# A change to a kernel

A Trainium2 kernel in raw Bass. Each change is traced through the code before it is run; then its result is given, and at the end why.

## The inputs

The reference program's inputs, by name, type and shape:

~~~text
x: float32 [1, 256, 512]
ctx_512: float32 [1, 4096, 128]
L0_xattn_Wq: float32 [2048, 512]
L0_xattn_w_kc_q: float32 [16, 128, 384]
L0_xattn_w_kc_kv: float32 [16, 128, 128]
L0_xattn_W_qr: float32 [16, 384, 64]
L0_xattn_W_kr: float32 [16, 128, 64]
L0_xattn_Wo: float32 [512, 2048]
L0_attn_Wqa: float32 [512, 128]
L0_attn_Wqb: float32 [128, 1536]
L0_attn_Wkva: float32 [512, 192]
L0_attn_Wkvb: float32 [128, 1024]
L0_attn_Wo: float32 [512, 512]
L0_ffn_router_w: float32 [32, 512]
L0_ffn_e_bias: float32 [32]
L0_ffn_W_gate: float32 [32, 512, 256]
L0_ffn_W_up: float32 [32, 512, 256]
L0_ffn_W_down: float32 [32, 256, 512]
L0_ffn_shared_gate: float32 [512, 512]
L0_ffn_shared_up: float32 [512, 512]
L0_ffn_shared_down: float32 [512, 512]
~~~

## The kernel

This version passes the check below. Parts that the changes do not touch are left out, as marked.

~~~python
from contextlib import ExitStack
import numpy as np
import concourse.bass as bass
from concourse import mybir
F32 = mybir.dt.float32
BF16 = mybir.dt.bfloat16
ACT = mybir.ActivationFunctionType
ALU = mybir.AluOpType
AX = mybir.AxisListType
P = 128
T = 256
TT = T // P
D = 512
DC = D // P
L = 4096
LT = L // P
H = 16
NPAIR = H // 2
K = 128
CQ = 384
R = 64
GROUP = 4
SLOTS = 2 * LT // GROUP
HALF = SLOTS // 2
VW = 2 * K + 1
NH2 = 16
PE2, NOPE = 64, 32
QW = PE2 + NOPE
V2 = 32
E = 32
FI = 256
FC = FI // P
CAP = 10
SLOT = 32
GE = P // SLOT
NG = E // GE
W_GU = DC * 2 * FI
W_EXP = W_GU + FC * D
RING = 11
RING_LOW = 8
QK_BUFS, SM_BUFS = 4, 5
SH_EARLY = 2
XPW = E * CAP + SLOT - CAP
ROUTE_GROUPS, TOP_GROUPS, TOP_EXPERTS, ROUTE_SCALE = 8, 3, 4, 2.5
NEG = -3.0e38
EPS = 1e-5
C_ID, C_MASK, C_EARLY, C_ONES, C_IOTA, C_COS, C_SIN = 0, 128, 512, 640, 768, 784, 1040
C_END = 1296
W_PAIR = DC * 2 * K + (CQ // P) * 2 * K + (CQ // P) * 2 * R
def aux_plan():
    keys = [("k", c) for c in range(8)]
    maxima = [("m", c, j, st) for c in range(8) for j in range(2) for st in range(TT)]
    plan = [[] for _ in range(SLOTS)]
    for s in range(8):
        plan[s] = [keys.pop(0)] + [maxima.pop(0) for _ in range(2 if s else 0)]
    for s in range(8, 14):
        plan[s] = [maxima.pop(0) for _ in range(3)]
    plan[14] = [("t", 0), ("t", 1)]
    n = 0
    for s in range(SLOTS):
        for i, step in enumerate(plan[s]):
            plan[s][i] = (n, step)
            n += 1
    return plan, n
PLAN, AUX = aux_plan()
LAST_KEY = max(n for s in PLAN for n, step in s if step[0] == "k")
LAST_MAX = max(n for s in PLAN for n, step in s if step[0] == "m")
def before_loop():
    pieces = []
    for h in range(H + 1):
        if h < H:
            pieces += [("hk", h, c) for c in range(DC)] + [("b", h)]
        if h:
            pieces.append(("e", h - 1))
    steps = [("x", n, step) for slot in PLAN for n, step in slot]
    order, pieces = pieces[:ROPE_AFTER], pieces[ROPE_AFTER:]
    for n in range(4):
        order += [("rope", n)] + pieces[:PER_ROPE]
        pieces = pieces[PER_ROPE:]
    while pieces:
        order.append(pieces.pop(0))
        if len(steps) > 2:
            order.append(steps.pop(0))
    return order + steps
ROPE_AFTER, PER_ROPE = 18, 8
BEFORE = before_loop()
PAIR_BUFS = 6
def wait(eng, sem, value):
    if isinstance(value, int) and value <= 0:
        return
    eng.wait_ge(sem, value)
def wait_apart(eng, sem, value, passed):
    if not isinstance(value, int):
        eng.wait_ge(sem, value)
        eng.sem_inc(passed, 1)
    else:
        wait(eng, sem, value)
def layer(nc, a, out, stage=3):
    with ExitStack() as ctx:
        def sb(name, shape, dt=F32):
            return ctx.enter_context(nc.sbuf_tensor(name, shape, dt))
        def ps(name, cols):
            return ctx.enter_context(nc.psum_tensor(name, [P, cols], F32))
        def sem(name):
            return ctx.enter_context(nc.semaphore(name))
        top = [0]
        arena = sb("arena", [P, 53100])
        def cut(cols, at=None):
            o = top[0] if at is None else at
            if at is None:
                top[0] += cols
            return arena[:, o:o + cols]
        vx = cut(LT * VW // 2).bitcast(BF16).rearrange("p (t w) -> p t w", w=VW)
        kt_hi = cut(L // 2).bitcast(BF16)
# ... lines 115 to 125 left out
        q_at = top[0]
        q1_all = cut(H * T // 2).bitcast(BF16).rearrange("p (h s) -> p h s", h=H)
        q2_all = cut(H * T // 2).bitcast(BF16).rearrange("p (h s) -> p h s", h=H)
        r_at = top[0]
# ... lines 130 to 136 left out
        w_at = top[0]
        wkr_hi = cut(512).bitcast(BF16)
        wkr_lo = cut(512).bitcast(BF16)
        wkr_now = cut(128).bitcast(BF16).rearrange("p (b n) -> p b n", b=2)
        q_max = cut(256).bitcast(BF16).rearrange("p (j s) -> p j s", j=2)
        q1 = cut(256).bitcast(BF16).rearrange("p (j s) -> p j s", j=2)
        q2 = cut(256).bitcast(BF16).rearrange("p (j s) -> p j s", j=2)
        ident_b = cut(64).bitcast(BF16)
        bn = cut(16)
        mv = cut(8)
        maxes = cut(32).rearrange("p (j s c) -> p (j s) c", j=2, s=TT)
        mx4 = cut(4)
        negm = cut(2).bitcast(BF16)
        rsum = cut(2)
        ctx_in = arena[:, k1_at:k1_at + L].rearrange("p (t d) -> p t d", t=LT)
# ... lines 152 to 200 left out
        psO = [ps(f"psO{i}", 512) for i in range(2)]
        psA = [ps(f"psA{i}", 512) for i in range(2)]
        psE = [psS[0][:, 0:512], psS[0][:, 512:1024]]
        psF = [psS[1][:, 0:512], psS[1][:, 512:1024]]
# ... lines 205 to 207 left out
        ld_wkv, ld_wo1 = sem("ld_wkv"), sem("ld_wo1")
        dve_step, act_step = sem("dve_step"), sem("act_step")
        ident_done = sem("ident_done")
        ln_var, ln_std, ln_xn, ln_tr, ln_T = (sem(n) for n in ("ln_var", "ln_std", "ln_xn", "ln_tr", "ln_T"))
        rot_done, kr_done, vhi_done, vlo_done, krT_done, kthi_done, ktlo_done = (
            sem(n) for n in ("rot_done", "kr_done", "vhi_done", "vlo_done", "krT_done", "kthi_done", "ktlo_done"))
        ones_done, wkr_split = sem("ones_done"), sem("wkr_split")
        b_mm, b_copied, qhk_mm, qhk_copied, q_mm, qhi_done, qlo_done = (
            sem(n) for n in ("b_mm", "b_copied", "qhk_mm", "qhk_copied", "q_mm", "qhi_done", "qlo_done"))
        s_scores, s_phi, s_pf, s_plo, s_pv, s_out = (
            sem(n) for n in ("s_scores", "s_phi", "s_pf", "s_plo", "s_pv", "s_out"))
        s_aux, s_khi, s_free, s_negm, s_mx, s_rsum = (sem(n) for n in ("s_aux", "s_khi", "s_free", "s_negm", "s_mx", "s_rsum"))
        k_copied = [sem(f"k_copied{j}") for j in range(2)]
        qmax_copied = sem("qmax_copied")
        ctx_sum, ctx_done = sem("ctx_sum"), sem("ctx_done")
        ct_mm, ct_copied, lat_mm, lat_copied, o1_mm, x1_done = (
            sem(n) for n in ("ct_mm", "ct_copied", "lat_mm", "lat_copied", "o1_mm", "x1_done"))
        stored = sem("stored")
        ld_wa, ld_wo2, ld_qb, ld_kvb, ld_router, ld_bias = (
            sem(n) for n in ("ld_wa", "ld_wo2", "ld_qb", "ld_kvb", "ld_router", "ld_bias"))
        qa_mm, qa_copied, kpe_mm, kpe_done, kpe_spread, qk_copied, v_mm, v_copied = (
            sem(n) for n in ("qa_mm", "qa_copied", "kpe_mm", "kpe_done", "kpe_spread", "qk_copied", "v_mm", "v_copied"))
        q2_mm, q2_done, s2_mm, s2_max, s2_exp, pT_mm, pT_copied, o2_mm, o2_done, o2T_mm, o2T_copied, x2_mm, x2_done = (
            sem(n) for n in ("q2_mm", "q2_done", "s2_mm", "s2_max", "s2_exp", "pT_mm", "pT_copied", "o2_mm", "o2_done",
                             "o2T_mm", "o2T_copied", "x2_mm", "x2_done"))
        ld_shared = [sem(f"ld_shared{i}") for i in range(3)]
# ... lines 234 to 238 left out
        sh_mm, sh_silu, sh_done, gu_mm, gu_silu, hid_done, hT_mm, hT_copied, y_mm, y_copied, comb_mm, x3_done = (
            sem(n) for n in ("sh_mm", "sh_silu", "sh_done", "gu_mm", "gu_silu", "hid_done", "hT_mm", "hT_copied",
                             "y_mm", "y_copied", "comb_mm", "x3_done"))
        sp_passed, pool_passed = sem("sp_passed"), sem("pool_passed")
        block = ctx.enter_context(nc.Block())
        @block.sync
        def _(sp):
# ... lines 246 to 248 left out
                sp.dma_start(w_pair[:, n, :], a["w_pair"][n]).then_inc(ld_pair[n], 16)
            sp.dma_start(ctx_in, a["ctx"]).then_inc(ld_ctx, 16)
            sp.dma_start(rope, a["rope"]).then_inc(ld_rope, 16)
            for n in range(2, NPAIR):
                if n >= PAIR_BUFS:
                    sp.wait_ge(b_mm, 2 * (n - PAIR_BUFS + 1))
                sp.dma_start(w_pair[:, n % PAIR_BUFS, :], a["w_pair"][n]).then_inc(ld_pair[n % PAIR_BUFS], 16)
                if n == 2:
                    sp.dma_start(wkr_in, a["w_kr"]).then_inc(ld_wkr, 16)
            def copy_keys(q):
                for j in range(2):
                    src = slice(R * j, R * j + R)
                    wait_apart(sp, s_free, q * AUX + LAST_KEY + 1, sp_passed)
                    wait_apart(sp, s_scores, (q - 1) * SLOTS + HALF * (j + 1), sp_passed)
                    sp.dma_start(k1[0:R, j, :], k_hi[src, :]).then_inc(k_copied[j], 16)
                    sp.dma_start(k1[R:2 * R, j, :], k_lo[src, :]).then_inc(k_copied[j], 16)
                    sp.dma_start(k2[0:R, j, :], k_hi[src, :]).then_inc(k_copied[j], 16)
                    sp.dma_start(q1[:, j, :], q1_all[:, bass.ds(q * 2 + j, 1), :].rearrange("p a s -> p (a s)")).then_inc(k_copied[j], 16)
                    sp.dma_start(q2[0:R, j, :], q2_all[0:R, bass.ds(q * 2 + j, 1), :].rearrange("p a s -> p (a s)")).then_inc(k_copied[j], 16)
            sp.wait_ge(qhi_done, 2)
            sp.wait_ge(qlo_done, 2)
            copy_keys(0)
            sp.wait_ge(qhi_done, H)
            sp.wait_ge(qlo_done, H)
            sp.dma_start(w_a, a["w_a"]).then_inc(ld_wa, 16)
# ... lines 274 to 276 left out
            sp.dma_start(wo1, a["w_o1"]).then_inc(ld_wo1, 16)
            with sp.Fori(1, NPAIR) as q:
                copy_keys(q)
            sp.wait_ge(s_pv, NPAIR * SLOTS)
            sp.dma_start(w_qb, a["w_qb"]).then_inc(ld_qb, 16)
            sp.dma_start(w_kvb, a["w_kvb"]).then_inc(ld_kvb, 16)
            sp.wait_ge(ctx_done, H)
            sp.dma_start(wo2, a["w_o2"]).then_inc(ld_wo2, 16)
            def load_expert(e, part, done):
                sp.dma_start(ring[e % RING][:, part], a["w_exp"][e][:, part]).then_inc(done[e % RING], 16)
# ... lines 287 to 307 left out
            sp.wait_ge(stored, 16)
        @block.gpsimd
        def _(pool):
            for n in range(4):
                if n == 0:
                    pool.wait_ge(ld_ctx, 16)
                    pool.wait_ge(ld_rope, 16)
                wait(pool, kr_done, n - 1)
                t = slice(8 * n, 8 * n + 8)
                for half in range(2):
                    sin = rope[:, t, 1, 32 * half:32 * half + 32].unsqueeze(3).to_broadcast([P, 8, 32, 2])
                    o = slice(64 * half, 64 * half + 64)
                    i = slice(64 - 64 * half, 128 - 64 * half)
                    nc.gpsimd.tensor_tensor(kr2[:, n % 2, :, o].rearrange("p t (i e) -> p t i e", e=2),
                                            ctx_in[:, t, i].rearrange("p t (i e) -> p t i e", e=2),
                                            sin, ALU.mult).then_inc(rot_done, 1)
            def bring(q):
                wait_apart(pool, s_aux, (q - 1) * AUX + LAST_MAX + 1, pool_passed)
                h = q * 2
                nc.gpsimd.tensor_copy(q_max, q1_all[:, bass.ds(h, 2), :]).then_inc(qmax_copied, 1)
                nc.gpsimd.tensor_copy(wkr_now[:, 0, :], wkr_hi[:, bass.ds(q * P, P)]).then_inc(qmax_copied, 1)
                nc.gpsimd.tensor_copy(wkr_now[:, 1, :], wkr_lo[:, bass.ds(q * P, P)]).then_inc(qmax_copied, 1)
            pool.wait_ge(qhi_done, 2)
            pool.wait_ge(wkr_split, 2)
            bring(0)
            pool.wait_ge(kr_done, 4)
            pool.wait_ge(qmax_copied, 3)
            one2 = float(np.array([0x3F803F80], np.uint32).view(np.float32)[0])
            nc.gpsimd.memset(arena[R:R + 1, k2_at:k2_at + L], one2).then_inc(ones_done, 1)
            pool.wait_ge(ones_done, 1)
            def normalise(h):
                o = ctx_all[:, :, bass.ds(h, 1), :].rearrange("p s a d -> p (s a) d")
                wait_apart(pool, s_rsum, h + 1, pool_passed)
                nc.gpsimd.tensor_tensor(o, raw[:, :, 0:K], raw[:, :, K + 1:VW], ALU.add).then_inc(ctx_sum, 1)
                wait_apart(pool, ctx_sum, h + 1, pool_passed)
                nc.gpsimd.tensor_tensor(o, o, rsum.unsqueeze(2).to_broadcast([P, TT, K]), ALU.mult).then_inc(ctx_done, 1)
            pool.wait_ge(qhi_done, H)
            bring(1)
            normalise(0)
            with pool.Fori(2, NPAIR) as q:
                bring(q)
                normalise(q * 2 - 3)
                normalise(q * 2 - 2)
            for h in range(H - 3, H):
                normalise(h)
            pool.wait_ge(q2_mm, NH2)
            nc.gpsimd.memset(arena[:, q_at:q_at + 2048], 0.0).then_inc(cleared, 1)
            pool.wait_ge(x2_mm, 1)
            nc.gpsimd.memset(xpT[:, :, E * CAP:XPW], 0.0).then_inc(cleared, 1)
        @block.scalar
        def _(act):
            def std(n):
                act.wait_ge(ln_var, n)
                nc.scalar.activation(mv.rearrange("p (s c) -> p s c", c=4)[:, 0:TT, 2], mv.rearrange("p (s c) -> p s c", c=4)[:, 0:TT, 1], ACT.Sqrt).then_inc(ln_std, 1)
                for s in range(TT):
                    act.wait_ge(ln_tr, TT * (n - 1) + s + 1)
                    nc.scalar.copy(xnT[:, :, P * s:P * s + P], psE[s].rearrange("p (c s) -> p c s", c=DC)).then_inc(ln_T, 1)
            std(1)
            def rope_high(n):
                act.wait_ge(kr_done, n + 1)
                nc.scalar.copy(vx[:, 8 * n:8 * n + 8, 0:K], kr[:, n % 2]).then_inc(vhi_done, 1)
                act.wait_ge(krT_done, n + 1)
                nc.scalar.copy(kt_hi[:, 1024 * n:1024 * n + 1024], psS[0][:, :]).then_inc(kthi_done, 1)
                if n == 0:
                    act.wait_ge(ld_wkr, 16)
                    nc.scalar.copy(wkr_hi, wkr_in).then_inc(wkr_split, 1)
            def query(what, h):
                if what == "hk":
                    act.wait_ge(qhk_mm, h + 1)
                    wait(act, q_mm, h - 1)
                    nc.scalar.copy(qhk[:, h % 2, :], psO[h % 2][:, 0:T]).then_inc(qhk_copied, 1)
                elif what == "b":
                    act.wait_ge(b_mm, h + 1)
                    nc.scalar.copy(b_dup[:, h % 2, :].rearrange("p (a r) -> p a r", a=2),
                                   psF[h % 2][:, 0:R].unsqueeze(1).to_broadcast([P, 2, R])).then_inc(b_copied, 1)
                else:
                    act.wait_ge(q_mm, h + 1)
                    nc.scalar.copy(q1_all[:, h, :], psF[h % 2][:, T:2 * T]).then_inc(qhi_done, 1)
            def aux(q, n, step):
                if step[0] == "k":
                    act.wait_ge(s_aux, q * AUX + n + 1)
                    wait(act, k_copied[0], q * 80)
                    wait(act, k_copied[1], q * 80)
                    nc.scalar.copy(k_hi[:, 512 * step[1]:512 * step[1] + 512], psA[n % 2][:, :]).then_inc(s_khi, 1)
                elif step[0] == "t":
                    act.wait_ge(s_aux, q * AUX + n + 1)
                    nc.scalar.copy(q2[R:R + 1, step[1], :], psA[n % 2][R:R + 1, 0:T]).then_inc(s_free, 1)
            def head_out(p, j):
                hd = p * 2 + j
                act.wait_ge(s_pv, hd * HALF + HALF)
                wait(act, ctx_done, hd)
                for st in range(TT):
                    nc.scalar.copy(raw[:, st, :], psO[st][:, 0:VW]).then_inc(s_out, 1)
            def body(p, ahead=True):
                for s in range(SLOTS):
                    t = p * SLOTS + s
                    act.wait_ge(s_scores, t + 1)
                    wait(act, s_pv, t - 1)
                    nc.scalar.activation(p_hi[:, s % 2, :], psS[s % 2][:, :], ACT.Exp).then_inc(s_phi, 1)
                    wait(act, s_plo, t - 1)
                    nc.scalar.activation(p_f[:, s % 2, :], psS[s % 2][:, :], ACT.Exp).then_inc(s_pf, 1)
                    if s == HALF:
                        head_out(p, 0)
                    if s == 0 and not (isinstance(p, int) and p == 0):
                        head_out(p - 1, 1)
                    if ahead:
                        for n, step in PLAN[s]:
                            aux(p + 1, n, step)
            for what, n, *rest in BEFORE:
                if what == "rope":
                    rope_high(n)
                elif what == "x":
                    aux(0, n, *rest)
                elif what != "hk" or rest[0] == DC - 1:
                    query(what, n)
            body(0)
            with act.Fori(1, NPAIR - 1) as p:
                body(p)
            body(NPAIR - 1, ahead=False)
            head_out(NPAIR - 1, 1)
            for h in range(H):
                act.wait_ge(ct_mm, h + 1)
                wait(act, lat_mm, h - 1)
                nc.scalar.copy(ctxT[:, h % 2, :], psS[0][:, 512 * (h % 2):512 * (h % 2) + T]).then_inc(ct_copied, 1)
            std(2)
            act.wait_ge(qa_mm, 1)
            nc.scalar.copy(qa, psA[0][:, 0:T]).then_inc(qa_copied, 1)
            act.wait_ge(qa_mm, 2)
            nc.scalar.copy(ckv, psA[1][:, 0:T]).then_inc(qa_copied, 1)
            def nope_part(h):
                act.wait_ge(q2_mm, h + 1)
                wait(act, s2_mm, h - QK_BUFS + 1)
                nc.scalar.copy(qk[PE2:QW, h % QK_BUFS, :], psE[h % 2][PE2:QW, :]).then_inc(qk_copied, 1)
                if h == 0:
                    for st in range(TT):
                        act.wait_ge(v_mm, st + 1)
                        nc.scalar.copy(v2[:, st, :], psA[st][:, :]).then_inc(v_copied, 1)
            def exps(h):
                m = sm[:, h % SM_BUFS, :]
                act.wait_ge(s2_max, h + 1)
                nc.scalar.activation(m[:, 0:P], m[:, 0:P], ACT.Exp, bias=negm2[:, h, 0:1],
                                     accum_out=sums2[:, 0, h:h + 1]).then_inc(s2_exp, 1)
                nc.scalar.activation(m[:, P:3 * P], m[:, P:3 * P], ACT.Exp, bias=negm2[:, h, 1:2],
                                     accum_out=sums2[:, 1, h:h + 1]).then_inc(s2_exp, 1)
            def weights_back(h):
                act.wait_ge(pT_mm, h + 1)
                wait(act, o2_mm, h - 1)
                nc.scalar.copy(pT[:, h % 2, :], psA[h % 2][:, 0:3 * P]).then_inc(pT_copied, 1)
            act.wait_ge(kpe_done, 1)
            nc.scalar.copy(qk[0:PE2, 1:QK_BUFS, T:2 * T], qk[0:PE2, 0:1, T:2 * T].to_broadcast([PE2, QK_BUFS - 1, T])).then_inc(kpe_spread, 1)
            for i in range(NH2 + 3):
                if i < NH2:
# ... lines 460 to 464 left out
            act.wait_ge(o2T_mm, 1)
            nc.scalar.copy(xnT.rearrange("p c s -> p (c s)"), psS[0][:, :]).then_inc(o2T_copied, 1)
            std(3)
            def group_silu(g):
                act.wait_ge(gu_mm, g + 1)
                wait(act, hT_mm, g - 1)
                nc.scalar.activation(hid[:, g % 2, :], psF[g % 2][:, 0:FI], ACT.Silu).then_inc(gu_silu, 1)
            def group_back(g):
                act.wait_ge(hT_mm, g + 1)
                wait(act, y_mm, g - 1)
                nc.scalar.copy(hT[:, g % 2].rearrange("p c n -> p (c n)"), psE[g % 2][:, 0:FI]).then_inc(hT_copied, 1)
            def weights_by_slot():
                for i in range(NG // 2):
                    act.wait_ge(owT_mm, i + 1)
                    nc.scalar.copy(owT[:, 2 * i:2 * i + 2, :].rearrange("p g t -> p (g t)"), psA[i % 2][:, :]).then_inc(owT_copied, 1)
            act.wait_ge(logit_mm, 1)
            nc.scalar.activation(small[0], psA[0][:, 0:TT * E], ACT.Exp, scale=-1.0).then_inc(sig_exp, 1)
            for i in range(DC):
                if i == SH_EARLY:
                    for c in range(DC):
                        act.wait_ge(xp_mm, c + 1)
                        nc.scalar.copy(xpT[:, c, 0:E * CAP], psE[c % 2][:, 0:E * CAP]).then_inc(xp_copied, 1)
                    group_silu(0)
                    weights_by_slot()
# ... lines 489 to 495 left out
        def _(dve):
            def low_query(h):
                dve.wait_ge(qhi_done, h + 1)
                nc.vector.tensor_tensor(q2_all[0:R, h, :], psF[h % 2][0:R, T:2 * T], q1_all[0:R, h, :], ALU.subtract).then_inc(qlo_done, 1)
            steps = [0]
            def link(ins):
                steps[0] += 1
                ins.then_inc(dve_step, 1)
                dve.wait_ge(dve_step, steps[0])
            def layernorm(n):
                st = bn[:, 0:12].rearrange("p (s c) -> p s c", c=6)
# ... lines 507 to 522 left out
            def rope_rows(n):
                t = slice(8 * n, 8 * n + 8)
                if n == 0:
                    dve.wait_ge(ld_ctx, 16)
                    dve.wait_ge(ld_rope, 16)
                wait(dve, vhi_done, n - 1)
                wait(dve, krT_done, n - 1)
                link(nc.vector.tensor_tensor(kr[:, n % 2].rearrange("p t (i e) -> p t i e", e=2),
                                             ctx_in[:, t, :].rearrange("p t (i e) -> p t i e", e=2),
                                             rope[:, t, 0, :].unsqueeze(3).to_broadcast([P, 8, 64, 2]), ALU.mult))
                dve.wait_ge(rot_done, 2 * n + 2)
                nc.vector.tensor_tensor(kr[:, n % 2], kr[:, n % 2], kr2[:, n % 2], ALU.add).then_inc(kr_done, 1)
            def rope_low(n):
                t = slice(8 * n, 8 * n + 8)
                dve.wait_ge(vhi_done, n + 1)
                nc.vector.tensor_tensor(vx[:, t, K + 1:VW], kr[:, n % 2], vx[:, t, 0:K], ALU.subtract).then_inc(vlo_done, 1)
                dve.wait_ge(vlo_done, n + 1)
                dve.wait_ge(kthi_done, n + 1)
                nc.vector.tensor_tensor(kt_lo[:, 1024 * n:1024 * n + 1024], psS[0][:, :],
                                        kt_hi[:, 1024 * n:1024 * n + 1024], ALU.subtract).then_inc(ktlo_done, 1)
                if n == 0:
                    dve.wait_ge(wkr_split, 1)
                    nc.vector.tensor_tensor(wkr_lo, wkr_in, wkr_hi, ALU.subtract).then_inc(wkr_split, 1)
            def aux(q, n, step):
                if step[0] == "t":
                    return
                dve.wait_ge(s_aux, q * AUX + n + 1)
                if step[0] == "k":
                    c = slice(512 * step[1], 512 * step[1] + 512)
                    dve.wait_ge(s_khi, q * 8 + step[1] + 1)
                    nc.vector.tensor_tensor(k_lo[:, c], psA[n % 2][:, :], k_hi[:, c], ALU.subtract).then_inc(s_free, 1)
                elif step[0] == "m":
                    _, c, j, st = step
                    nc.vector.reduce_max(maxes[:, TT * j + st, c:c + 1], psA[n % 2][:, :], AX.X).then_inc(s_free, 1)
                if n == LAST_MAX:
                    dve.wait_ge(s_free, q * AUX + n + 1)
                    nc.vector.reduce_max(mx4, maxes, AX.X).then_inc(s_mx, 1)
                    dve.wait_ge(s_mx, q + 1)
                    nc.vector.tensor_scalar_mul(negm, mx4, -1.0).then_inc(s_negm, 1)
            def one_over_sum(p, j):
                hd = p * 2 + j
                dve.wait_ge(s_out, hd * 2 + 2)
                wait(dve, ctx_done, hd)
                nc.vector.reciprocal(rsum, raw[:, :, K]).then_inc(s_rsum, 1)
            def body(p, ahead=True):
                for s in range(SLOTS):
                    t = p * SLOTS + s
                    dve.wait_ge(s_pf, t + 1)
                    wait(dve, s_pv, t - 1)
                    nc.vector.tensor_tensor(p_lo[:, s % 2, :], p_f[:, s % 2, :], p_hi[:, s % 2, :], ALU.subtract).then_inc(s_plo, 1)
                    if s == HALF:
                        one_over_sum(p, 0)
                    if s == 0 and not (isinstance(p, int) and p == 0):
                        one_over_sum(p - 1, 1)
                    if ahead:
                        for n, step in PLAN[s]:
                            aux(p + 1, n, step)
            for what, n, *rest in BEFORE:
                if what == "e":
                    low_query(n)
                elif what == "rope":
                    if n == 0:
                        rope_rows(0)
                    if n < 3:
                        rope_rows(n + 1)
                    rope_low(n)
                elif what == "x":
                    aux(0, n, *rest)
            body(0)
            with dve.Fori(1, NPAIR - 1) as p:
                body(p)
            body(NPAIR - 1, ahead=False)
            one_over_sum(NPAIR - 1, 1)
            for h in range(H):
                dve.wait_ge(lat_mm, h + 1)
                wait(dve, o1_mm, h - 1)
                nc.vector.tensor_copy(latT[:, h % 2, :], psA[h % 2][:, 0:T]).then_inc(lat_copied, 1)
            dve.wait_ge(o1_mm, H)
            for st in range(TT):
# ... lines 602 to 606 left out
            def roped(out_ap, bank, b):
                link(nc.vector.tensor_tensor(out_ap, bank[0:PE2, 0:T], cos2[0:PE2, :], ALU.mult))
                link(nc.vector.tensor_tensor(rope_b[0:PE2, b, :], bank[0:PE2, T:2 * T], sin2[0:PE2, :], ALU.mult))
                return nc.vector.tensor_tensor(out_ap, out_ap, rope_b[0:PE2, b, :], ALU.add)
            dve.wait_ge(kpe_mm, 1)
            roped(qk[0:PE2, 0, T:2 * T], psO[0], 0).then_inc(kpe_done, 1)
            dve.wait_ge(kpe_done, 1)
            scale = float(np.float32(1.0) / np.sqrt(np.float32(QW)))
            for h in range(NH2 + 1):
# ... lines 616 to 619 left out
                if h:
# ... lines 621 to 624 left out
                    link(nc.vector.scalar_tensor_tensor(m, psF[g % 2][:, 0:3 * P], scale, const[:, C_MASK:C_MASK + 3 * P], ALU.mult, ALU.add))
                    nc.vector.tensor_reduce(negm2[:, g, 0:1], m[:, 0:P], AX.X, ALU.max, negate=True)
                    nc.vector.tensor_reduce(negm2[:, g, 1:2], m[:, P:3 * P], AX.X, ALU.max, negate=True).then_inc(s2_max, 1)
            dve.wait_ge(s2_exp, 2 * NH2)
            link(nc.vector.reciprocal(rsum2.rearrange("p s h -> p (s h)"), sums2.rearrange("p s h -> p (s h)")))
# ... lines 630 to 634 left out
            for st in range(TT):
                ins = nc.vector.tensor_tensor(x[:, st, :], psA[st][:, :], x[:, st, :], ALU.add)
            ins.then_inc(x2_done, 1)
            dve.wait_ge(x2_done, 1)
            layernorm(3)
            def te(i):
                return small[i].rearrange("p (t e) -> p t e", t=TT)
            def first(out_ap, v, width, count, tmp):
                top8, gt, eq, cum, left = tmp
                n = slice(0, width)
                for t in range(TT):
                    link(nc.vector.max(top8[:, t, 0:8], v[:, t, n]))
                for t in range(TT):
                    thr = top8[:, t, count - 1:count]
                    link(nc.vector.tensor_scalar(gt[:, t, n], v[:, t, n], thr, None, ALU.is_gt))
                    link(nc.vector.tensor_scalar(eq[:, t, n], v[:, t, n], thr, None, ALU.is_equal))
# ... lines 651 to 671 left out
            link(nc.vector.tensor_tensor(small[6][:, 16:32], s2[:, :, 0], s2[:, :, 1], ALU.max))
            link(nc.vector.tensor_tensor(gs, gs, small[6][:, 16:32], ALU.max))
            tmp = [te(7), te(8), te(9), te(10), te(11)]
            gsel = small[6][:, 32:48]
# ... lines 676 to 681 left out
            wsum = small[6][:, 0:2]
            link(nc.vector.reduce_sum(wsum, te(5), AX.X))
            link(nc.vector.tensor_scalar_add(wsum, wsum, 1e-20))
            link(nc.vector.reciprocal(small[6][:, 2:4], wsum))
# ... lines 686 to 688 left out
            dve.wait_ge(pos_mm, 1)
            link(nc.vector.tensor_tensor(small[7], psA[1][:, 0:TT * E], small[7], ALU.add))
            dve.wait_ge(cleared, 2)
            slot_of = te(7)
# ... lines 693 to 699 left out
            def shared_product(i):
                dve.wait_ge(sh_silu, i + 1)
                nc.vector.tensor_tensor(hs[:, i, :], sh_bank[i][:, T:2 * T], hs[:, i, :], ALU.mult).then_inc(sh_done, 1)
            for i in range(SH_EARLY):
                shared_product(i)
            for g in range(NG):
# ... lines 706 to 708 left out
                wait(dve, comb_mm, g - 1)
                nc.vector.tensor_copy(y[:, g % 2, :], psA[g % 2][:, :]).then_inc(y_copied, 1)
                if g == 0:
                    for i in range(SH_EARLY, DC):
# ... lines 713 to 718 left out
        def _(pe):
            mm = nc.tensor.matmul
            def xn_transposes(n):
                for s in range(TT):
                    pe.wait_ge(ln_xn, TT * (n - 1) + s + 1)
                    for c in range(DC):
                        last = nc.tensor.transpose(psE[s][:, P * c:P * c + P], xn[:, s, P * c:P * c + P], ident)
                    last.then_inc(ln_tr, 1)
# ... lines 727 to 729 left out
            def rope_transposes(n):
                pe.wait_ge(kr_done, n + 1)
                wait(pe, ktlo_done, n)
                for i in range(8):
                    last = nc.tensor.transpose(psS[0][:, P * i:P * i + P], kr[:, n % 2, i, :], ident)
                last.then_inc(krT_done, 1)
            def query(what, h, c=0):
# ... lines 737 to 741 left out
                if what == "hk":
# ... lines 743 to 746 left out
                    if c == DC - 1:
                        last.then_inc(qhk_mm, 1)
                elif what == "b":
                    wait(pe, qlo_done, h - 1)
                    wait(pe, qhi_done, h - 1)
                    for c in range(3):
                        last = mm(psF[h % 2][:, 0:R], wk[:, c, K * j:K * j + K], wr[:, c, R * j:R * j + R], start=c == 0, stop=c == 2)
                    last.then_inc(b_mm, 1)
                else:
                    pe.wait_ge(b_copied, h + 1)
                    pe.wait_ge(qhk_copied, h + 1)
                    mm(psF[h % 2][:, T:2 * T], b_dup[:, h % 2, :], qhk[:, h % 2, :], start=True, stop=True).then_inc(q_mm, 1)
            def aux(q, n, step):
                bank = psA[n % 2]
                wait(pe, s_free, q * AUX + n - 1)
                if step[0] == "k":
                    c = slice(512 * step[1], 512 * step[1] + 512)
                    if step[1] == 0:
                        pe.wait_ge(qmax_copied, q * 3 + 3)
                    mm(bank[:, :], wkr_now[:, 0, :], kt_hi[:, c], start=True, stop=False)
                    mm(bank[:, :], wkr_now[:, 0, :], kt_lo[:, c], start=False, stop=False)
                    mm(bank[:, :], wkr_now[:, 1, :], kt_hi[:, c], start=False, stop=True).then_inc(s_aux, 1)
                elif step[0] == "m":
                    _, c, j, st = step
                    if j == 0 and st == 0:
                        pe.wait_ge(s_khi, q * 8 + c + 1)
                    r = slice(R * j, R * j + R)
                    mm(bank[:, :], q_max[r, j, P * st:P * st + P], k_hi[r, 512 * c:512 * c + 512], start=True, stop=True).then_inc(s_aux, 1)
                else:
                    j = step[1]
                    pe.wait_ge(s_negm, q + 1)
                    for st in range(TT):
                        last = mm(bank[R:R + 1, P * st:P * st + P], negm[:, TT * j + st:TT * j + st + 1], ident_b, start=True, stop=True)
                    last.then_inc(s_aux, 1)
            def aux_part(q, s, part):
                for n, step in PLAN[s][part]:
                    aux(q, n, step)
            def scores(p, s):
                if s == SLOTS:
                    p, s = p + 1, 0
                j, g = s // HALF, s % HALF
                wait(pe, s_pf, p * SLOTS + s - 1)
                if g == 0:
                    pe.wait_ge(k_copied[j], p * 80 + 80)
                    pe.wait_ge(s_free, p * AUX + AUX - 1 + j)
                for i in range(GROUP):
                    l = slice(P * (GROUP * g + i), P * (GROUP * g + i) + P)
                    o = psS[s % 2][:, T * i:T * i + T]
                    mm(o, k1[:, j, l], q1[:, j, :], start=True, stop=False)
                    last = mm(o, k2[0:R + 1, j, l], q2[0:R + 1, j, :], start=False, stop=True)
                last.then_inc(s_scores, 1)
            def context_hi(p, s):
                g, t = s % HALF, p * SLOTS + s
                pe.wait_ge(s_phi, t + 1)
                for st in range(TT):
                    if g == 0:
                        wait(pe, s_out, p * 4 + 2 * (s // HALF) - 1 + st)
                    for i in range(GROUP):
                        mm(psO[st][:, 0:VW], p_hi[:, s % 2, T * i + P * st:T * i + P * st + P], vx[:, GROUP * g + i, :],
                           start=g == 0 and i == 0, stop=False)
            def context_lo(p, s):
                g, t = s % HALF, p * SLOTS + s
                pe.wait_ge(s_plo, t + 1)
                for i in range(GROUP):
                    for st in range(TT):
                        last = mm(psO[st][:, 0:K + 1], p_lo[:, s % 2, T * i + P * st:T * i + P * st + P], vx[:, GROUP * g + i, 0:K + 1],
                                  start=False, stop=g == HALF - 1 and i == GROUP - 1)
                last.then_inc(s_pv, 1)
            def body(p, ahead=True):
                for s in range(SLOTS):
                    if s < SLOTS - 1 or ahead:
                        scores(p, s + 1)
                    early = 0 if s == SLOTS - 2 else 1
                    if ahead:
                        aux_part(p + 1, s, slice(0, early))
                    context_hi(p, s)
                    if ahead:
                        aux_part(p + 1, s, slice(early, 2))
                    context_lo(p, s)
                    if ahead:
                        aux_part(p + 1, s, slice(2, None))
            for what, n, *rest in BEFORE:
                if what == "rope":
                    rope_transposes(n)
                elif what != "x":
                    query(what, n, *rest)
                else:
                    if n == 0:
                        pe.wait_ge(ktlo_done, 4)
# ... lines 836 to 842 left out
            body(0)
            with pe.Fori(1, NPAIR - 1) as p:
                body(p)
            body(NPAIR - 1, ahead=False)
            pe.wait_ge(ctx_done, H)
            pe.wait_ge(s_out, 2 * H)
            pe.wait_ge(ld_wkv, 16)
            pe.wait_ge(ld_wo1, 16)
            for h in range(H + 2):
# ... lines 852 to 856 left out
                if 1 <= h <= H:
                    g = h - 1
                    pe.wait_ge(ct_copied, g + 1)
                    wait(pe, lat_copied, g - 1)
                    mm(psA[g % 2][:, 0:T], wkv[:, g, :], ctxT[:, g % 2, :], start=True, stop=True).then_inc(lat_mm, 1)
                if h >= 2:
                    g = h - 2
# ... lines 864 to 871 left out
            for n, w in enumerate((w_qa, w_kva)):
                for c in range(DC):
                    last = mm(psA[n][:, 0:T], w[:, c, :], xnT[:, c, :], start=c == 0, stop=c == DC - 1)
                last.then_inc(qa_mm, 1)
            pe.wait_ge(x1_done, 1)
# ... lines 877 to 882 left out
            def values():
                for st in range(TT):
                    mm(psA[st][:, :], ckv[:, P * st:P * st + P], w_vb, start=True, stop=True).then_inc(v_mm, 1)
            def queries(h):
                if h == 0:
                    pe.wait_ge(ld_qb, 16)
                wait(pe, q2_done, h - 1)
                wait(pe, qk_copied, h - 1)
                bank = psE[h % 2]
                mm(bank[0:QW, 0:T], w_qb[:, h, NOPE:P], qa, start=True, stop=True)
                mm(bank[0:PE2, T:2 * T], w_qb[:, h, 0:PE2], qa, start=True, stop=True)
                mm(bank[PE2:QW, T:2 * T], w_kb[:, h, :], ckv, start=True, stop=True).then_inc(q2_mm, 1)
            def scores2(h):
                if h == 0:
                    pe.wait_ge(kpe_spread, 1)
                pe.wait_ge(q2_done, h + 1)
                pe.wait_ge(qk_copied, h + 1)
                wait(pe, s2_max, h - 1)
                q, k = qk[0:QW, h % QK_BUFS, 0:T], qk[0:QW, h % QK_BUFS, T:2 * T]
                mm(psF[h % 2][:, 0:P], q[:, 0:P], k[:, 0:P], start=True, stop=True)
                mm(psF[h % 2][:, P:3 * P], q[:, P:T], k, start=True, stop=True).then_inc(s2_mm, 1)
            def transposes2(h):
                if h == 0:
                    pe.wait_ge(v_copied, TT)
                pe.wait_ge(s2_exp, 2 * h + 2)
                wait(pe, pT_copied, h - 1)
                for i in range(3):
                    last = nc.tensor.transpose(psA[h % 2][:, P * i:P * i + P], sm[:, h % SM_BUFS, P * i:P * i + P], ident)
                last.then_inc(pT_mm, 1)
            def values2(h):
                pe.wait_ge(pT_copied, h + 1)
                w = slice(V2 * h, V2 * h + V2)
                mm(psO[0][:, w], pT[:, h % 2, 0:P], v2[:, 0, w], start=True, stop=True)
                mm(psO[1][:, w], pT[:, h % 2, P:2 * P], v2[:, 0, w], start=True, stop=False)
                mm(psO[1][:, w], pT[:, h % 2, 2 * P:3 * P], v2[:, 1, w], start=False, stop=True).then_inc(o2_mm, 1)
# ... lines 918 to 946 left out
            def shared_hidden(i):
                for n, w in enumerate((sg, su)):
                    if i == 0:
                        pe.wait_ge(ld_shared[n], 16)
                    for c in range(DC):
                        last = mm(sh_bank[i][:, T * n:T * n + T], w[:, c, P * i:P * i + P], xnT[:, c, :], start=c == 0, stop=c == DC - 1)
                last.then_inc(sh_mm, 1)
            def shared_out(i):
                if i == 0:
                    pe.wait_ge(ld_shared[2], 16)
                pe.wait_ge(sh_done, i + 1)
                for st in range(TT):
                    mm(psO[st][:, :], hs[:, i, P * st:P * st + P], sd[:, i, :], start=False, stop=False)
# ... lines 960 to 965 left out
            mm(psA[1][:, E:2 * E], ones, chosen[:, 0, :], start=True, stop=False)
            mm(psA[1][:, E:2 * E], early, chosen[:, 1, :], start=False, stop=True).then_inc(pos_mm, 1)
            pe.wait_ge(oh_done, TT)
            pe.wait_ge(cleared, 2)
# ... lines 970 to 974 left out
            def weights_by_slot():
                pe.wait_ge(ow_done, TT)
                for i in range(NG // 2):
                    wait(pe, owT_copied, i - 1)
                    for n in range(2):
                        for st in range(TT):
                            o = T * n + P * st
                            last = nc.tensor.transpose(psA[i % 2][:, o:o + P], ow[:, st, GE * (2 * i + n):GE * (2 * i + n + 1), :].rearrange("p e s -> p (e s)"), ident)
                    last.then_inc(owT_mm, 1)
            pe.wait_ge(xp_copied, DC)
            def gate_up(g):
                pe.wait_ge(sh_done, min(g, 1) + 1)
                wait(pe, hid_done, g - 1)
                for j in range(GE):
                    e = GE * g + j
                    pe.wait_ge(ld_gu[e % RING], 16 * (e // RING + 1))
                for c in range(DC):
                    for j in range(GE):
                        e = GE * g + j
                        last = mm(psF[g % 2][SLOT * j:SLOT * j + SLOT, :], xpT[:, c, CAP * e:CAP * e + SLOT], ring[e % RING][:, 2 * FI * c:2 * FI * (c + 1)],
                                  start=c == 0, stop=c == DC - 1)
                last.then_inc(gu_mm, 1)
# ... lines 997 to 1016 left out
            def combine(g):
                if g == 0:
                    pe.wait_ge(sh_done, DC)
                pe.wait_ge(y_copied, g + 1)
                for st in range(TT):
                    last = mm(psO[st][:, :], owT[:, g, P * st:P * st + P], y[:, g % 2, :], start=g == 0, stop=g == NG - 1)
                last.then_inc(comb_mm, 1)
# ... lines 1024 to 1058 left out
def rows(w, parts=P):
    return np.asarray(w).reshape(-1, parts, w.shape[1]).transpose(1, 0, 2)
# ... lines 1061 to 1092 left out
def kernel(**inputs):
    import concourse.bacc as bacc
    from concourse.bass_utils import run_bass_kernel_spmd
    nc = bacc.Bacc("TRN2", target_bir_lowering=False, num_devices=1)
    arrays = lay_out(inputs)
    aps = {n: nc.dram_tensor(n, v.shape, F32, kind="ExternalInput").ap() for n, v in arrays.items()}
    out = nc.dram_tensor("out", (1, T, D), F32, kind="ExternalOutput").ap()
    layer(nc, aps, out)
    r = run_bass_kernel_spmd(nc, [arrays], core_ids=[0])
    return r.results[0]["out"]
~~~

## The check

Each version is built for the chip and then run in the instruction-level simulator with its race detector on. The run must end, and the outputs must be finite and agree with the reference within bounds. A version can fail by a data race, a semaphore race, a deadlock, NaN or inf, wrong values, a read of memory that it has not written, or a refusal by the build. The simulator fills memory that was never written with NaN and refuses most reads of bytes that still belong to an earlier tile.

## Change 1, to the kernel above

~~~diff
--- before.py
+++ after.py
@@ -48,14 +48,14 @@
 C_END = 1296
 W_PAIR = DC * 2 * K + (CQ // P) * 2 * K + (CQ // P) * 2 * R
 def aux_plan():
-    keys = [("k", c) for c in range(8)]
-    maxima = [("m", c, j, st) for c in range(8) for j in range(2) for st in range(TT)]
+    maxima = [("m", c, j, st) for j in range(2) for c in range(8) for st in range(TT)]
     plan = [[] for _ in range(SLOTS)]
-    for s in range(8):
-        plan[s] = [keys.pop(0)] + [maxima.pop(0) for _ in range(2 if s else 0)]
-    for s in range(8, 14):
-        plan[s] = [maxima.pop(0) for _ in range(3)]
-    plan[14] = [("t", 0), ("t", 1)]
+    for s in range(HALF):
+        plan[s] = [("k", s)] + [maxima.pop(0) for _ in range(2 if s else 0)]
+    for s, count in zip(range(HALF, 15), (3, 3, 2, 3, 2, 3, 2)):
+        plan[s] = [maxima.pop(0) for _ in range(count)]
+    plan[10].append(("t", 0))
+    plan[15] = [("t", 1)]
     n = 0
     for s in range(SLOTS):
         for i, step in enumerate(plan[s]):
@@ -64,7 +64,9 @@
     return plan, n
 PLAN, AUX = aux_plan()
 LAST_KEY = max(n for s in PLAN for n, step in s if step[0] == "k")
-LAST_MAX = max(n for s in PLAN for n, step in s if step[0] == "m")
+LAST_MAX = [max(n for s in PLAN for n, step in s if step[0] == "m" and step[2] == j) for j in range(2)]
+KIND = [step[0] for s in PLAN for n, step in s]
+AUX_DVE = AUX - 2
 def before_loop():
     pieces = []
     for h in range(H + 1):
@@ -79,12 +81,14 @@
         pieces = pieces[PER_ROPE:]
     while pieces:
         order.append(pieces.pop(0))
-        if len(steps) > 2:
+        if len(steps) > 1:
             order.append(steps.pop(0))
     return order + steps
 ROPE_AFTER, PER_ROPE = 18, 8
 BEFORE = before_loop()
 PAIR_BUFS = 6
+def freed(n):
+    return sum(kind != "t" for kind in KIND[:n + 1])
 def wait(eng, sem, value):
     if isinstance(value, int) and value <= 0:
         return
@@ -217,8 +221,9 @@
         s_scores, s_phi, s_pf, s_plo, s_pv, s_out = (
             sem(n) for n in ("s_scores", "s_phi", "s_pf", "s_plo", "s_pv", "s_out"))
         s_aux, s_khi, s_free, s_negm, s_mx, s_rsum = (sem(n) for n in ("s_aux", "s_khi", "s_free", "s_negm", "s_mx", "s_rsum"))
+        s_row = sem("s_row")
         k_copied = [sem(f"k_copied{j}") for j in range(2)]
-        qmax_copied = sem("qmax_copied")
+        qmax_copied, wkr_copied = sem("qmax_copied"), sem("wkr_copied")
         ctx_sum, ctx_done = sem("ctx_sum"), sem("ctx_done")
         ct_mm, ct_copied, lat_mm, lat_copied, o1_mm, x1_done = (
             sem(n) for n in ("ct_mm", "ct_copied", "lat_mm", "lat_copied", "o1_mm", "x1_done"))
@@ -258,7 +263,7 @@
             def copy_keys(q):
                 for j in range(2):
                     src = slice(R * j, R * j + R)
-                    wait_apart(sp, s_free, q * AUX + LAST_KEY + 1, sp_passed)
+                    wait_apart(sp, s_free, q * AUX_DVE + freed(LAST_KEY), sp_passed)
                     wait_apart(sp, s_scores, (q - 1) * SLOTS + HALF * (j + 1), sp_passed)
                     sp.dma_start(k1[0:R, j, :], k_hi[src, :]).then_inc(k_copied[j], 16)
                     sp.dma_start(k1[R:2 * R, j, :], k_lo[src, :]).then_inc(k_copied[j], 16)
@@ -321,17 +326,20 @@
                     nc.gpsimd.tensor_tensor(kr2[:, n % 2, :, o].rearrange("p t (i e) -> p t i e", e=2),
                                             ctx_in[:, t, i].rearrange("p t (i e) -> p t i e", e=2),
                                             sin, ALU.mult).then_inc(rot_done, 1)
-            def bring(q):
-                wait_apart(pool, s_aux, (q - 1) * AUX + LAST_MAX + 1, pool_passed)
-                h = q * 2
-                nc.gpsimd.tensor_copy(q_max, q1_all[:, bass.ds(h, 2), :]).then_inc(qmax_copied, 1)
-                nc.gpsimd.tensor_copy(wkr_now[:, 0, :], wkr_hi[:, bass.ds(q * P, P)]).then_inc(qmax_copied, 1)
-                nc.gpsimd.tensor_copy(wkr_now[:, 1, :], wkr_lo[:, bass.ds(q * P, P)]).then_inc(qmax_copied, 1)
+            def bring_weights(q):
+                wait_apart(pool, s_aux, (q - 1) * AUX + LAST_KEY + 1, pool_passed)
+                nc.gpsimd.tensor_copy(wkr_now[:, 0, :], wkr_hi[:, bass.ds(q * P, P)]).then_inc(wkr_copied, 1)
+                nc.gpsimd.tensor_copy(wkr_now[:, 1, :], wkr_lo[:, bass.ds(q * P, P)]).then_inc(wkr_copied, 1)
+            def bring_queries(q):
+                wait_apart(pool, s_aux, (q - 1) * AUX + LAST_MAX[1] + 1, pool_passed)
+                nc.gpsimd.tensor_copy(q_max, q1_all[:, bass.ds(q * 2, 2), :]).then_inc(qmax_copied, 1)
             pool.wait_ge(qhi_done, 2)
             pool.wait_ge(wkr_split, 2)
-            bring(0)
+            bring_weights(0)
+            bring_queries(0)
             pool.wait_ge(kr_done, 4)
-            pool.wait_ge(qmax_copied, 3)
+            pool.wait_ge(qmax_copied, 1)
+            pool.wait_ge(wkr_copied, 2)
             one2 = float(np.array([0x3F803F80], np.uint32).view(np.float32)[0])
             nc.gpsimd.memset(arena[R:R + 1, k2_at:k2_at + L], one2).then_inc(ones_done, 1)
             pool.wait_ge(ones_done, 1)
@@ -342,12 +350,18 @@
                 wait_apart(pool, ctx_sum, h + 1, pool_passed)
                 nc.gpsimd.tensor_tensor(o, o, rsum.unsqueeze(2).to_broadcast([P, TT, K]), ALU.mult).then_inc(ctx_done, 1)
             pool.wait_ge(qhi_done, H)
-            bring(1)
+            bring_weights(1)
+            bring_queries(1)
+            bring_weights(2)
             normalise(0)
-            with pool.Fori(2, NPAIR) as q:
-                bring(q)
+            with pool.Fori(2, NPAIR - 1) as q:
+                bring_queries(q)
                 normalise(q * 2 - 3)
+                bring_weights(q + 1)
                 normalise(q * 2 - 2)
+            bring_queries(NPAIR - 1)
+            for h in range(H - 5, H - 3):
+                normalise(h)
             for h in range(H - 3, H):
                 normalise(h)
             pool.wait_ge(q2_mm, NH2)
@@ -391,7 +405,7 @@
                     nc.scalar.copy(k_hi[:, 512 * step[1]:512 * step[1] + 512], psA[n % 2][:, :]).then_inc(s_khi, 1)
                 elif step[0] == "t":
                     act.wait_ge(s_aux, q * AUX + n + 1)
-                    nc.scalar.copy(q2[R:R + 1, step[1], :], psA[n % 2][R:R + 1, 0:T]).then_inc(s_free, 1)
+                    nc.scalar.copy(q2[R:R + 1, step[1], :], psA[n % 2][R:R + 1, 0:T]).then_inc(s_row, 1)
             def head_out(p, j):
                 hd = p * 2 + j
                 act.wait_ge(s_pv, hd * HALF + HALF)
@@ -554,11 +568,12 @@
                 elif step[0] == "m":
                     _, c, j, st = step
                     nc.vector.reduce_max(maxes[:, TT * j + st, c:c + 1], psA[n % 2][:, :], AX.X).then_inc(s_free, 1)
-                if n == LAST_MAX:
-                    dve.wait_ge(s_free, q * AUX + n + 1)
-                    nc.vector.reduce_max(mx4, maxes, AX.X).then_inc(s_mx, 1)
-                    dve.wait_ge(s_mx, q + 1)
-                    nc.vector.tensor_scalar_mul(negm, mx4, -1.0).then_inc(s_negm, 1)
+                if n in LAST_MAX:
+                    j = LAST_MAX.index(n)
+                    dve.wait_ge(s_free, q * AUX_DVE + freed(n))
+                    nc.vector.reduce_max(mx4[:, TT * j:TT * j + TT], maxes[:, TT * j:TT * j + TT, :], AX.X).then_inc(s_mx, 1)
+                    dve.wait_ge(s_mx, q * 2 + j + 1)
+                    nc.vector.tensor_scalar_mul(negm[:, TT * j:TT * j + TT], mx4[:, TT * j:TT * j + TT], -1.0).then_inc(s_negm, 1)
             def one_over_sum(p, j):
                 hd = p * 2 + j
                 dve.wait_ge(s_out, hd * 2 + 2)
@@ -758,23 +773,32 @@
                     mm(psF[h % 2][:, T:2 * T], b_dup[:, h % 2, :], qhk[:, h % 2, :], start=True, stop=True).then_inc(q_mm, 1)
             def aux(q, n, step):
                 bank = psA[n % 2]
-                wait(pe, s_free, q * AUX + n - 1)
+                if n >= 2 and KIND[n - 2] == "t":
+                    pe.wait_ge(s_row, q * 2 + KIND[:n - 1].count("t"))
+                elif n >= 2:
+                    pe.wait_ge(s_free, q * AUX_DVE + freed(n - 2))
+                else:
+                    wait(pe, s_free, (q - 1) * AUX_DVE + freed(AUX - 2 + n))
+                    if n == 1:
+                        wait(pe, s_row, q * 2)
                 if step[0] == "k":
                     c = slice(512 * step[1], 512 * step[1] + 512)
                     if step[1] == 0:
-                        pe.wait_ge(qmax_copied, q * 3 + 3)
+                        pe.wait_ge(wkr_copied, q * 2 + 2)
                     mm(bank[:, :], wkr_now[:, 0, :], kt_hi[:, c], start=True, stop=False)
                     mm(bank[:, :], wkr_now[:, 0, :], kt_lo[:, c], start=False, stop=False)
                     mm(bank[:, :], wkr_now[:, 1, :], kt_hi[:, c], start=False, stop=True).then_inc(s_aux, 1)
                 elif step[0] == "m":
                     _, c, j, st = step
+                    if j == 0 and c == 0 and st == 0:
+                        pe.wait_ge(qmax_copied, q + 1)
                     if j == 0 and st == 0:
                         pe.wait_ge(s_khi, q * 8 + c + 1)
                     r = slice(R * j, R * j + R)
                     mm(bank[:, :], q_max[r, j, P * st:P * st + P], k_hi[r, 512 * c:512 * c + 512], start=True, stop=True).then_inc(s_aux, 1)
                 else:
                     j = step[1]
-                    pe.wait_ge(s_negm, q + 1)
+                    pe.wait_ge(s_negm, q * 2 + j + 1)
                     for st in range(TT):
                         last = mm(bank[R:R + 1, P * st:P * st + P], negm[:, TT * j + st:TT * j + st + 1], ident_b, start=True, stop=True)
                     last.then_inc(s_aux, 1)
@@ -788,7 +812,7 @@
                 wait(pe, s_pf, p * SLOTS + s - 1)
                 if g == 0:
                     pe.wait_ge(k_copied[j], p * 80 + 80)
-                    pe.wait_ge(s_free, p * AUX + AUX - 1 + j)
+                    pe.wait_ge(s_row, p * 2 + j + 1)
                 for i in range(GROUP):
                     l = slice(P * (GROUP * g + i), P * (GROUP * g + i) + P)
                     o = psS[s % 2][:, T * i:T * i + T]
@@ -816,7 +840,7 @@
                 for s in range(SLOTS):
                     if s < SLOTS - 1 or ahead:
                         scores(p, s + 1)
-                    early = 0 if s == SLOTS - 2 else 1
+                    early = 0 if s == SLOTS - 1 else 1
                     if ahead:
                         aux_part(p + 1, s, slice(0, early))
                     context_hi(p, s)
~~~

### Trace

1. The diff, in order.
- `aux_plan`: maxima now run j-major; new counts for slots 8 to 14; ("t", 0) goes to slot 10 and ("t", 1) to slot 15.
- `LAST_MAX` becomes a list of two; `KIND`, `AUX_DVE` and `freed` are new.
- `before_loop` holds back one step instead of two.
- New semaphores `s_row` and `wkr_copied`; `qmax_copied` now counts 1 per pair.
- `copy_keys` waits on a new `s_free` count.
- Pool: `bring` splits into `bring_weights` (`wkr_now`) and `bring_queries` (`q_max`); its loop is cut to 2..6 with a tail.
- ACT: the row copy to `q2[R]` increments `s_row`.
- DVE: `mx4` and `negm` are made per j.
- PE: bank waits, `wkr_copied`, `qmax_copied`, `s_negm`, the `s_row` wait in `scores`, and `early`.

2. The plan in numbers. SLOTS=16, HALF=8. Slot 0 holds k0 as n=0. Slot s in 1..7 holds the key at n=3s-2 and maxima at 3s-1 and 3s, ending at 21. Slots 8 to 14 hold 22-24, 25-27, 28-29 with t0=30, 31-33, 34-35, 36-38 and 39-40. Slot 15 holds t1=41. Maxima: 14+18=32. AUX=42, `AUX_DVE`=40, `LAST_KEY`=19. Of the j=0 maxima, 14 are in slots 1..7 and the last two are n=22 and 23, so `LAST_MAX`=[23, 40]. All 32 pops succeed.

3. Who increments `s_free`? The DVE key subtraction and the maxima, 40 per pair; ACT now uses only `s_row`, 2 per pair. `freed(19)`=20, `freed(23)`=24, `freed(40)`=40, `freed(41)`=40. Each of the two has one in-order source, so no foreign increment can meet a wait.

4. Can a `psA` bank be overwritten early? For n>=2 the previous user is n-2. At n=32 that is t0, and the wait is `s_row` >= 2q+1. At n=31 it is n=29, `s_free` >= 40q+29. At n=41 it is n=39, with `freed(39)`=39. At n=0 the previous user is n=40 of q-1: (q-1)*40+40=40q. At n=1 it is t1 of q-1, and `wait(pe, s_row, q * 2)` covers it. For q=0 both are 0 and skipped on unused banks. ACT's read of a key bank is covered since DVE waits `s_khi` before its own read.

5. Do the j-major maxima read `k_hi` before it exists? Slot 1 has c=0 and slot 7 has c=6, each after its key in the previous slot, with `s_khi` >= 8q+c+1. c=7 is at n=22 and waits 8q+8. Every j=1 maximum follows that on PE, so `if j == 0 and st == 0` still covers all chunks. ACT's next overwrite of `k_hi` waits `s_aux` >= 42(q+1)+1, behind all maxima of q, since matmuls complete in program order as the Trainium skill's tensor engine page states. Its `k_copied` waits protect the DMA reads.

6. The `negm` chain. At n=23 DVE waits `s_free` >= 40q+24, its own last maximum, then reduces `maxes[:, 0:2, :]` to `mx4[:, 0:2]`. It waits `s_mx` >= 2q+1 and writes `negm[:, 0:2]`. At n=40 the values are 40q+40 and 2q+2. The completion waits matter: the Trainium skill's vector engine page warns that DRAIN does not secure same-engine read-after-write. Shapes [P,2,8] to [P,2] are legal. Could `negm[:, 0:2]` be overwritten before t0 of the previous pair reads it? DVE at n=23 has waited for `s_aux` 42q+24, beyond that transpose. PE at t0 waits `s_negm` 2q+1, at t1 2q+2. Each half is written before its first read.

7. The bias row in `q2`. ACT writes `q2[R,0]` after `s_aux` 42q+31, in body(q-1) slot 10. Scores of head 0 for pair q-1 are slots 0..7, issued by slot 6, so their reads are complete. t1 is issued in slot 15; `scores(p, 15)` was issued in slot 14. In slot 15 PE first issues `scores(p+1, 0)`, ahead of t1. Does it need t1? It reads j=0 only and waits `s_row` >= 2(p+1)+1, reached by t0. `scores(p+1, 8)` waits 2(p+1)+2. For p=7 that is 16, the total. The DMA writes rows 0..R-1 only, disjoint from row R.

8. Can t1 hang slot 15? With `early`=0 it runs after `context_hi`. It needs `s_negm` from DVE slot 14, whose n=40 PE issued before `context_lo(14)`. DVE reaches it after the slot 14 subtraction, which needs only `s_pf` and `s_pv` from earlier slots. t0 is in `slice(2, None)` after `context_lo(10)`; ACT has finished its slot 10 exponentials by then and waits only for t0. No cycle forms.

9. `copy_keys`: `s_free` >= 40q+20 is exactly the n=19 subtraction; q=0 gives 20, q=7 gives 300 of 320. `s_scores` and the 80 per pair are unchanged.

10. Pool weights. `bring_weights(q)` waits `s_aux` 42(q-1)+20, all keys of q-1. q=0 skips, q=1 waits 20, q=2 waits 62, reached in body(0) slot 7. Does that stall `normalise(0)` harmfully? Head 0 leaves `psO` at slot 8, later. PE k0 of pair q wants 2q+2, and the two copies per call give it. The loop's `bring_weights(q + 1)` waits 42q+20 in body(q-1) slot 7, while `normalise(2q-3)` before it belongs to body(q-1) slot 0 and `normalise(2q-2)` after it to slot 8. The order matches the producers.

11. Pool queries. `bring_queries(q)` waits 42(q-1)+41, the last reader n=40 of q-1, in body(q-2) slot 14. PE waits `qmax_copied` q+1 at the first maximum, slot 1 of body(q-1). For q=2: 83, after `normalise(0)`, before `normalise(1)`. The loop runs q=2..6, heads 1..10 and weights 3..7; the tail does queries 7, then heads 11, 12, then 13..15. All 16 heads and 8 pairs occur once. The last `bring_weights(7)` waits 272, queries 7 waits 293.

12. Before the loop. 46 pieces remain after the rope part and 41 steps interleave, t1 last. t0 now runs among query pieces. Engines walk one `BEFORE` list; its waits point to x23 or earlier banks. Queries use `psO` and `psF`, not `psA`. `q2` columns are already written by `copy_keys(0)` after n=19, before t0 can be reached. The initialisation of `ident_b` and the PE lines around the x steps are left out; nothing is assumed of them.

13. Build. Two semaphores are added; the extra register waits are of a form already present. No new tile is cut.

14. Weighing. No printed line yields a race, hang or stale read. The riskiest new access is `scores(p+1, 0)` reading `q2[R,0]` ahead of t1; `pe.wait_ge(s_row, p * 2 + j + 1)` closes it. The remaining doubt is the unseen `ident_b` ordering and lines around `BEFORE`. The forecast is a pass.

Verdict before the run: it passes the check (chance of passing: 90 in 100).

### Result

The version passed the check.

## Why change 1 passed

A near version failed with a semaphore race:

~~~text
SemaphoreRace: Activation (I-527) increments semaphore 145:s_free from 30 to 31 and is not ordered after PE (I-2727)'s wait for it >= 30, which can be met by DVE (I-1404) (incremented it to 30) and also by this update: on hardware the wait may pass after either.
~~~

From that version to this one (the hunks that bear on the fault; 3 others are left out):

~~~diff
--- before.py
+++ after.py
@@ -66,5 +66,6 @@
 LAST_KEY = max(n for s in PLAN for n, step in s if step[0] == "k")
 LAST_MAX = [max(n for s in PLAN for n, step in s if step[0] == "m" and step[2] == j) for j in range(2)]
-ROW_STEP = [n for s in PLAN for n, step in s if step[0] == "t"]
+KIND = [step[0] for s in PLAN for n, step in s]
+AUX_DVE = AUX - 2
 def before_loop():
     pieces = []
@@ -87,4 +88,6 @@
 BEFORE = before_loop()
 PAIR_BUFS = 6
+def freed(n):
+    return sum(kind != "t" for kind in KIND[:n + 1])
 def wait(eng, sem, value):
     if isinstance(value, int) and value <= 0:
@@ -219,4 +222,5 @@
             sem(n) for n in ("s_scores", "s_phi", "s_pf", "s_plo", "s_pv", "s_out"))
         s_aux, s_khi, s_free, s_negm, s_mx, s_rsum = (sem(n) for n in ("s_aux", "s_khi", "s_free", "s_negm", "s_mx", "s_rsum"))
+        s_row = sem("s_row")
         k_copied = [sem(f"k_copied{j}") for j in range(2)]
         qmax_copied, wkr_copied = sem("qmax_copied"), sem("wkr_copied")
@@ -402,5 +406,5 @@
                 elif step[0] == "t":
                     act.wait_ge(s_aux, q * AUX + n + 1)
-                    nc.scalar.copy(q2[R:R + 1, step[1], :], psA[n % 2][R:R + 1, 0:T]).then_inc(s_free, 1)
+                    nc.scalar.copy(q2[R:R + 1, step[1], :], psA[n % 2][R:R + 1, 0:T]).then_inc(s_row, 1)
             def head_out(p, j):
                 hd = p * 2 + j
@@ -770,5 +774,12 @@
             def aux(q, n, step):
                 bank = psA[n % 2]
-                wait(pe, s_free, q * AUX + n - 1)
+                if n >= 2 and KIND[n - 2] == "t":
+                    pe.wait_ge(s_row, q * 2 + KIND[:n - 1].count("t"))
+                elif n >= 2:
+                    pe.wait_ge(s_free, q * AUX_DVE + freed(n - 2))
+                else:
+                    wait(pe, s_free, (q - 1) * AUX_DVE + freed(AUX - 2 + n))
+                    if n == 1:
+                        wait(pe, s_row, q * 2)
                 if step[0] == "k":
                     c = slice(512 * step[1], 512 * step[1] + 512)
~~~

The weak place is ("t", 0), n=30, now amid the j=1 maxima. The step after it, n=31, reuses `psA[1]`, which DVE reads at n=29. PE waits `pe.wait_ge(s_free, q * AUX_DVE + freed(n - 2))`, 40q+30. Only DVE increments `s_free`, in order, so 30 means the n=29 reduction has completed. The row copy increments `s_row` instead.

The near version used `wait(pe, s_free, q * AUX + n - 1)`, and ACT's row copy also incremented `s_free`. At q=0, n=31 that is a wait for 30. The message names such a wait, DVE's I-1404 raising the count to 30, and Activation's I-527 raising it to 31; likely these are n=31, n=29 and the n=30 copy. ACT needs only `s_aux` 31, and PE issues n=30 after `s_free` 29 and `s_negm` 1, so the n=29 reduction can still be running. ACT's increment could then release PE onto a bank under read, a hazard on a chip too (not run).

The old kernel shared the semaphore safely: both row steps came last, behind `pe.wait_ge(s_negm, q + 1)`, which followed every DVE maximum. The rule is that a wait must not be satisfiable by an increment that is ordered neither after the wait nor after the increments that the wait counts.

The trace in hindsight. The forecast was right. Step 3 decided it.
False: step 4, "`s_free` >= 40q+29" for n=31: `freed(29)` is 30, so the wait is for 40q+30. A wait for 40q+29 would have let PE overwrite `psA[1]` before the n=29 reduction had finished.
False: step 7, "For p=7 that is 16": 2(p+1)+2 is 18 at p=7; 16 belongs to p=6, pair 7.
False: step 8, "needs only `s_pf` and `s_pv` from earlier slots": `dve.wait_ge(s_pf, t + 1)` is slot 14's own exponential; no cycle follows.
False: step 12, "before t0 can be reached": at q=0 ACT waits only `s_aux` 31, not those DMAs; disjoint rows make it harmless.
Step 12 left `ident_b` and the unprinted PE lines open; the pass settles them for the checker only.

To carry over. When a step is moved into the middle of a sequence whose completions share one counting semaphore, check for each wait whether another engine's unordered increment can supply the count, and which later wait used to order it.
